# A change to a kernel

A Trainium2 kernel in Tile for eight cores. Each change is traced through the code before it is run; then its result is given, and at the end why.

## The inputs

From the reference program:

~~~python
kernel_name = 'mk_macaron_d1_jaxref_r4_d84acc'
~~~

The reference program's inputs, by name, type and shape, before any split over the cores:

~~~text
L0_attn_u: bfloat16 [2, 2048, 512]
L0_attn_W_in: bfloat16 [1160, 512]
L0_attn_conv_w: bfloat16 [640, 1, 4]
L0_attn_conv_b: bfloat16 [640]
L0_attn_W_out: bfloat16 [512, 512]
L0_attn_A_log: bfloat16 [8]
L0_attn_D_param: bfloat16 [8]
L0_attn_dt_bias: bfloat16 [8]
L0_ffn_W_up: bfloat16 [2048, 512]
L0_ffn_W_gate: bfloat16 [2048, 512]
L0_ffn_W_down: bfloat16 [512, 2048]
~~~

## The kernel

This version passes the check below.

~~~python
from contextlib import ExitStack
import ml_dtypes
import numpy as np
import concourse.bass as bass
from concourse import mybir
from concourse.libnrt import PhysicalAddress, get_dma_mask_from_physical, logical_to_physical_core_id
F32 = mybir.dt.float32
BF = mybir.dt.bfloat16
HF = mybir.dt.float16
ALU = mybir.AluOpType
ACTF = mybir.ActivationFunctionType
AX = mybir.AxisListType
GROUP = [list(range(8))]
LN_EPS = 1e-5
Q_EPS = 1e-8
def input_shard_spec():
    eight = ("core_a", "core_b", "hbm")
    return {
        "L0_attn_u": (None, eight, None),
        "L0_ffn_W_up": (eight, None),
        "L0_ffn_W_gate": (eight, None),
        "L0_attn_W_in": (eight, None),
        "L0_attn_W_out": (eight, None),
    }
def _tables():
    bf = ml_dtypes.bfloat16
    k, m = np.meshgrid(np.arange(128), np.arange(128), indexing="ij")
    triu = (k <= m).astype(np.float32)
    tril = (k > m).astype(np.float32)
    ones = np.ones((128, 128), np.float32)
    dupb = (k == m % 64).astype(np.float32)
    dupc = (k == 64 + m % 64).astype(np.float32)
    c16 = np.concatenate([tril, triu, ones], axis=1).astype(np.float16)
    cbf = np.concatenate([triu, dupb, dupc], axis=1).astype(bf)
    trep = np.repeat(triu[:, :, None], 16, axis=2).reshape(128, 2048).astype(np.float16)
    hot = np.zeros((16, 2, 4, 128), np.float32)
    for blk in range(2):
        for q in range(4):
            for h in range(2):
                hot[blk * 8 + 2 * q + h, blk, q, h * 64:h * 64 + 64] = 1.0
    hot = hot.reshape(16, 1024).astype(bf)
    per_core = np.zeros((8, 80), np.float32)
    for r in range(8):
        if r > 0:
            per_core[r, r - 1] = 1.0
        for s in range(8):
            per_core[r, 72 + s] = 0.0 if s < r else -1e30
            for u in range(8):
                per_core[r, 8 + s * 8 + u] = 1.0 if s < u < r else 0.0
    return c16, cbf, trep, hot, per_core
def kernel(tc, ins, outs):
    nc = tc.nc
    out = outs[0]
    c16_np, cbf_np, trep_np, hot_np, core_np = _tables()
    c16_d = nc.inline_tensor(c16_np, name="c16_table")
    cbf_d = nc.inline_tensor(cbf_np, name="cbf_table")
    trep_d = nc.inline_tensor(trep_np, name="trep_table")
    hot_d = nc.inline_tensor(hot_np, name="hot_table")
    core_d = nc.inline_tensor(core_np, name="core_table")
    def after(late, early):
        tc.add_manual_dep(late.ins, early.ins.name,
                          mybir.DependencyInfo(mybir.DependencyClass.Sync, mybir.DependencyReason.DATA), reason="order")
    def bc(ap, shape):
        return ap.to_broadcast(shape)
    es = ExitStack()
    with es:
        sb = es.enter_context(tc.sbuf_pool(name="persist", bufs=1))
        wk = es.enter_context(tc.sbuf_pool(name="work", bufs=3))
        w1 = es.enter_context(tc.sbuf_pool(name="work1", bufs=1))
        wk3 = es.enter_context(tc.sbuf_pool(name="work3", bufs=3))
        es.enter_context(tc.manual_schedule(engines={mybir.EngineType.PE, mybir.EngineType.Activation, mybir.EngineType.DVE, mybir.EngineType.Pool}))
        pu = es.enter_context(tc.psum_pool(name="pu", bufs=3))
        pm = es.enter_context(tc.psum_pool(name="pm", bufs=3))
        py = es.enter_context(tc.psum_pool(name="py", bufs=2))
        wu = sb.tile([128, 2, 512], BF, name="wu")
        wg = sb.tile([128, 2, 512], BF, name="wg")
        wd = sb.tile([128, 4, 8, 32], BF, name="wd")
        x0 = [sb.tile([128, 2, 512], BF, name=f"x0_{b}") for b in range(2)]
        idb_t = sb.tile([128, 128], BF, name="idb")
        idb = idb_t[:]
        u_in = ins["L0_attn_u"]
        nc.sync.dma_start(out=wu[:], in_=ins["L0_ffn_W_up"][:, :].rearrange("(t p) d -> p t d", p=128))
        nc.gpsimd.memset(idb, 0.0)
        nc.gpsimd.affine_select(out=idb, in_=idb, compare_op=ALU.not_equal, fill=1.0, base=0, pattern=[[-1, 128]], channel_multiplier=1)
        nc.sync.dma_start(out=wg[:], in_=ins["L0_ffn_W_gate"][:, :].rearrange("(t p) d -> p t d", p=128))
        nc.sync.dma_start(out=x0[0][:], in_=u_in[0].rearrange("(t p) d -> p t d", p=128))
        nc.sync.dma_start(out=x0[1][:], in_=u_in[1].rearrange("(t p) d -> p t d", p=128))
        w_in = ins["L0_attn_W_in"]
        wi = w1.tile([128, 2, 512], BF, name="wi", tag="AR")
        wo = w1.tile([64, 512], BF, name="wo", tag="Ed")
        nc.sync.dma_start(out=wi[:, 0, :], in_=w_in[0:128, :])
        nc.sync.dma_start(out=wi[0:18, 1, :], in_=w_in[127:145, :])
        nc.sync.dma_start(out=wo[:], in_=ins["L0_attn_W_out"][:, :])
        pid = nc.sync.partition_id()
        wd_v = ins["L0_ffn_W_down"][:, :].rearrange("(k p) (c j i) -> j k p c i", p=128, j=8, i=32)[bass.ds(pid, 1)]
        for k in range(4):
            nc.sync.dma_start(out=wd[:, k], in_=wd_v[:, k].rearrange("o p c i -> (o p) c i"))
        neg_half = sb.tile([128, 1], F32, name="neg_half")
        nc.gpsimd.memset(neg_half[:], -0.5)
        mean32 = sb.tile([128, 128], F32, name="mean32")
        nc.gpsimd.memset(mean32[:], 2.0 ** -21)
        onesr = sb.tile([1, 256], BF, name="onesr")
        nc.gpsimd.memset(onesr[:], 1.0)
        SBS = [[sb.tile([128, 4, 128], BF, name=f"SBS{b}{c}") for c in range(2)] for b in range(2)]
        for t in SBS[0] + SBS[1]:
            nc.gpsimd.memset(t[:], 0.0)
        part = sb.tile([128, 2, 3], F32, name="part")
        part2 = sb.tile([128, 3], F32, name="part2")
        nc.vector.memset(part[:, :, 2], Q_EPS * 2.0 ** 10)
        nc.vector.memset(part2[:, 2:3], Q_EPS * 2.0 ** 10)
        warm = sb.tile([128, 1], F32, name="warm")
        nc.scalar.activation(out=warm[:], in_=neg_half[:], func=ACTF.Silu)
        mm = nc.tensor.matmul
        def ln_stats(src, ti):
            st = wk3.tile([128, 6], F32, name="ln_st")
            mv = wk3.tile([128, 2], F32, name="ln_mv")
            rs = wk3.tile([128, 1], F32, name="ln_rs")
            nc.vector.bn_stats(st[:], src[:, ti, :])
            nc.vector.bn_aggr(mv[:], st[:])
            nc.vector.tensor_scalar(out=rs[:], in0=mv[:, 1:2], scalar1=LN_EPS, scalar2=None, op0=ALU.add)
            nc.gpsimd.tensor_tensor(out=rs[:], in0=rs[:], in1=neg_half[:], op=ALU.pow)
            return mv, rs
        def ln_norm(src, ti, stats):
            mv, rs = stats
            xn = wk3.tile([128, 512], BF, name="ln_xn")
            nc.vector.tensor_scalar(out=xn[:], in0=src[:, ti, :], scalar1=mv[:, 0:1], scalar2=rs[:],
                                    op0=ALU.subtract, op1=ALU.mult)
            return xn
        def ln_T(xn, ti, xnT):
            ps = pm.tile([128, 4, 128], BF, name="ps_m")
            for k in range(4):
                nc.tensor.transpose(ps[:, k, :], xn[:, k * 128:(k + 1) * 128], idb)
            nc.scalar.copy(out=xnT[:, :, ti * 128:(ti + 1) * 128], in_=ps[:])
        def ln_both(src):
            stats = [ln_stats(src, ti) for ti in range(2)]
            return [ln_norm(src, ti, stats[ti]) for ti in range(2)]
        W = [sb.tile([128, 8, 32, 8], BF, name=f"W{j}") for j in range(8)]
        DT = [sb.tile([128, 8, 512], BF, name=f"DT{a}") for a in range(2)]
        scl = sb.tile([128, 2], F32, name="scl")
        cout = sb.tile([128, 1], F32, name="cout")
        class Ffn:
            def __init__(self, xT, res, dst, hook=None, mid=None):
                self.xT, self.res, self.dst, self.hook, self.mid = xT, res, dst, hook, mid
                self.h = wk.tile([128, 16, 256], BF, name="h")
                self.todo = [(self.up, i) for i in range(16)] + [(self.down, i) for i in range(8)]
                self.pending = []
            def up(self, i):
                j, a = i // 2, i % 2
                ps = pu.tile([128, 2, 256], F32, name="ps_u")
                for g in range(2):
                    for k in range(4):
                        mm(ps[:, g, :], lhsT=W[j][:].rearrange("p r i m -> p (r i) m")[:, 128 * a:128 * a + 128, 4 * g + k],
                           rhs=self.xT[:, k, :], start=(k == 0), stop=(k == 3))
                def epi():
                    sl = wk3.tile([128, 256], BF, name="sl")
                    nc.scalar.activation(out=sl[:], in_=ps[:, 0, :], func=ACTF.Silu, scale=scl[:, 0:1])
                    nc.vector.tensor_tensor(out=self.h[:, i, :], in0=sl[:], in1=ps[:, 1, :], op=ALU.mult)
                return epi
            def down(self, i):
                ti, part4 = i // 4, i % 4
                if part4 == 0:
                    self.ps = pu.tile([128, 512], F32, name="ps_u")
                ps = self.ps
                for n in range(4 * part4, 4 * part4 + 4):
                    a, j = n // 8, n % 8
                    mm(ps[:], lhsT=self.h[:, 2 * j + a, ti * 128:(ti + 1) * 128], rhs=DT[a][:, j, :], start=(n == 0), stop=(n == 15))
                if part4 < 3:
                    return self.mid if i == 5 else None
                def epi():
                    nc.vector.scalar_tensor_tensor(out=self.dst[:, ti, :], in0=ps[:], scalar=cout[:], in1=self.res[:, ti, :],
                                                   op0=ALU.mult, op1=ALU.add)
                    if self.hook:
                        self.hook(ti)
                return epi
            def flush(self):
                while self.pending:
                    self.pending.pop(0)()
            def fill(self, n, hold=False):
                for _ in range(n):
                    if not self.todo:
                        break
                    f, i = self.todo.pop(0)
                    if f == self.down and i == 0:
                        self.flush()
                    new = f(i)
                    if not hold:
                        self.flush()
                    if new:
                        self.pending.append(new)
        wiS = sb.tile([128, 145, 4], BF, name="wiS")
        woS = sb.tile([128, 4, 64], BF, name="woS")
        WI = sb.tile([128, 8, 145, 4], BF, name="WI")
        WO = sb.tile([128, 8, 4, 64], BF, name="WO")
        WIv = WI[:].rearrange("p r i k -> p (r i) k")
        cwb = sb.tile([128, 5, 4], BF, name="cwb")
        cbr = sb.tile([1, 896], BF, name="cbr")
        hv = sb.tile([128, 3, 8], BF, name="hv")
        core = sb.tile([128, 80], F32, name="core")
        c16 = sb.tile([128, 384], HF, name="c16")
        cbf = sb.tile([128, 384], BF, name="cbf")
        trep = sb.tile([128, 128, 16], HF, name="trep")
        hot = sb.tile([16, 2, 4, 128], BF, name="hot")
        conv_b = ins["L0_attn_conv_b"]
        def row(ap):
            return ap.rearrange("(o f) -> o f", o=1)
        early = [
            (cwb[:], ins["L0_attn_conv_w"][:, :, :].rearrange("(f p) o j -> p f (o j)", p=128)),
            (hv[:, 0, :], ins["L0_attn_A_log"][:].partition_broadcast(128)),
            (hv[:, 1, :], ins["L0_attn_dt_bias"][:].partition_broadcast(128)),
            (hv[:, 2, :], ins["L0_attn_D_param"][:].partition_broadcast(128)),
            (cbf[:], cbf_d[:, :]),
        ]
        recp = sb.tile([128, 8, 6], F32, name="recp")
        recp2 = sb.tile([128, 8, 3], F32, name="recp2")
        thr = sb.tile([128, 2], F32, name="thr")
        sd = sb.tile([128, 1], F32, name="sd")
        junk = w1.tile([128, 1024], BF, name="junk", tag="Mm")
        for w, g, cut in ((wu, 0, 384), (wg, 1, 464)):
            flat = w[:].rearrange("p t d -> p (t d)")
            nc.vector.tensor_reduce(out=part[:, g, 0:1], in_=flat[:, 0:cut], axis=AX.X, op=ALU.add, apply_absolute_value=True)
            nc.scalar.activation(out=junk[:, cut:1024], in_=flat[:, cut:1024], func=ACTF.Abs, accum_out=part[:, g, 1:2])
        xnT = [sb.tile([128, 4, 256], BF, name=f"xnT{b}") for b in range(2)]
        qt = [sb.tile([128, 32, 8], BF, name=f"q{j}") for j in range(8)]
        qd = [sb.tile([128, 512], BF, name=f"qd{a}") for a in range(2)]
        x1 = [sb.tile([128, 2, 512], F32, name=f"x1_{b}") for b in range(2)]
        x2 = x1
        x3 = [sb.tile([128, 2, 512], BF, name=f"x3_{b}") for b in range(2)]
        x1stats = {}
        def hook1(b):
            def f(ti):
                x1stats[b, ti] = ln_stats(x1[b], ti)
            def mid():
                ln_T(ln_norm(x1[b], 0, x1stats[b, 0]), 0, xmTs[b])
            return f, mid
        F10 = Ffn(xnT[0], x0[0], x1[0], *hook1(0))
        def warm_up(n):
            ps = pu.tile([128, 512], F32, name="ps_u")
            for _ in range(n):
                mm(ps[:], lhsT=idb, rhs=wu[:, 0, :], start=True, stop=True)
        shared = [recp[:], recp2[:], WI[:], WO[:]] + [t[:] for t in W] + [t[:] for t in DT]
        pw = [py.tile([128, 8, 4, 32], BF, name="ps_y") for _ in range(2)]
        for w, p in ((wu, pw[0]), (wg, pw[1])):
            for t in range(2):
                for k in range(4):
                    nc.tensor.transpose(p[:, 4 * t:4 * t + 4, k, :], w[:, t, k * 128:(k + 1) * 128], idb)
        with tc.collective(replica_groups=GROUP, shared_outs=shared, sems=14) as cc:
            sems = list(cc.sems)
            def gather(dst, src, sem, pattern):
                n = cc.remote_dma_broadcast_einops(dst, src, remote_sem=sems[sem], repeat=pattern)
                cc.wait_inc(sems[sem], n, acquire=[dst])
            gather(recp[:], part[:].rearrange("p g k -> p (g k)"), 0, "R p f -> S p R f")
            stats0 = [ln_stats(x0[0], 0)]
            pwS = [w1.tile([128, 8, 4, 32], BF, name="pwS", tag=("rec", "snd_")[g]) for g in range(2)]
            def to_sbuf(t):
                for g in range(2):
                    nc.scalar.copy(out=pwS[g][:, 4 * t:4 * t + 4], in_=pw[g][:, 4 * t:4 * t + 4])
            to_sbuf(0)
            lsum = sb.tile([128, 4], F32, name="lsum")
            nc.scalar.activation(out=junk[:, 0:512], in_=x0[0][:, 1, :], func=ACTF.Identity, accum_out=lsum[:, 0:1])
            nc.gpsimd.tensor_scalar(out=lsum[:, 1:2], in0=lsum[:, 0:1], scalar1=-1.0 / 512, scalar2=None, op0=ALU.mult)
            nc.scalar.activation(out=junk[:, 0:512], in_=x0[0][:, 1, :], func=ACTF.Square, bias=lsum[:, 1:2], accum_out=lsum[:, 2:3])
            nc.gpsimd.tensor_scalar(out=lsum[:, 3:4], in0=lsum[:, 2:3], scalar1=1.0 / 512, scalar2=LN_EPS, op0=ALU.mult, op1=ALU.add)
            nc.gpsimd.tensor_tensor(out=lsum[:, 3:4], in0=lsum[:, 3:4], in1=neg_half[:], op=ALU.pow)
            to_sbuf(1)
            warm_up(2)
            ps0 = pm.tile([128, 48], F32, name="ps_m")
            mm(ps0[:], lhsT=mean32[:], rhs=recp[:].rearrange("p r k -> p (r k)"), start=True, stop=True)
            warm_up(4)
            nc.vector.tensor_reduce(out=thr[:], in_=ps0[:].rearrange("p (r g k) -> p g r k", r=8, k=3), axis=AX.XY, op=ALU.add)
            below = {}
            def below_of(j0, j1):
                for g in range(2):
                    a = w1.tile([128, j1 - j0, 4, 32], BF, name="qa", tag=("Ch", "xw")[g])
                    nc.vector.tensor_scalar(out=a[:], in0=pwS[g][:, j0:j1], scalar1=thr[:, g:g + 1], scalar2=0.0, op0=ALU.add, op1=ALU.is_lt)
                    for j in range(j0, j1):
                        below[g, j] = a[:, j - j0]
            def piece(j):
                for g in range(2):
                    last = nc.vector.scalar_tensor_tensor(out=qt[j][:, :, 4 * g:4 * g + 4].rearrange("p i k -> p k i"), in0=pwS[g][:, j],
                                                          scalar=thr[:, g:g + 1], in1=below[g, j], op0=ALU.is_gt, op1=ALU.subtract)
                gather(W[j][:], qt[j][:], 1 + j, "R p i m -> S p R i m")
                return last
            below_of(0, 1)
            piece(0)
            xn = [ln_norm(x0[0], 0, stats0[0])]
            ln_T(xn[0], 0, xnT[0])
            xn.append(wk3.tile([128, 512], BF, name="ln_xn"))
            nc.vector.tensor_scalar(out=xn[1][:], in0=x0[0][:, 1, :], scalar1=lsum[:, 1:2], scalar2=lsum[:, 3:4], op0=ALU.add, op1=ALU.mult)
            ln_T(xn[1], 1, xnT[0])
            ps = pm.tile([128, 4, 146], BF, name="ps_m")
            for k in range(4):
                nc.tensor.transpose(ps[:, k, 0:128], wi[:, 0, k * 128:(k + 1) * 128], idb)
                nc.tensor.transpose(ps[:, k, 128:146], wi[0:18, 1, k * 128:(k + 1) * 128], idb[0:18, 0:18])
            nc.scalar.copy(out=wiS[:, 0:128, :], in_=ps[:, :, 0:128].rearrange("p k i -> p i k"))
            nc.scalar.copy(out=wiS[:, 128:145, :], in_=ps[:, :, 129:146].rearrange("p k i -> p i k"))
            ps = pm.tile([128, 4, 64], BF, name="ps_m")
            for k in range(4):
                nc.tensor.transpose(ps[:, k, :], wo[:, k * 128:(k + 1) * 128], idb[0:64, 0:64])
            nc.scalar.copy(out=woS[:], in_=ps[:])
            below_of(1, 2)
            piece(1)
            nc.vector.tensor_scalar(out=scl[:], in0=thr[:], scalar1=2.0, scalar2=None, op0=ALU.mult)
            below_of(2, 4)
            piece(2)
            F10.fill(1)
            piece(3)
            below_of(4, 8)
            F10.fill(1)
            piece(4)
            F10.fill(1)
            wd_flat = wd[:].rearrange("p k c i -> p (k c i)")
            piece(5)
            F10.fill(1)
            nc.scalar.activation(out=junk[:, 0:512], in_=wd_flat[:, 0:512], func=ACTF.Abs, accum_out=part2[:, 0:1])
            F10.fill(1)
            nc.scalar.activation(out=junk[:, 512:1024], in_=wd_flat[:, 512:1024], func=ACTF.Abs, accum_out=part2[:, 1:2])
            gather(recp2[:], part2[:], 9, "R p f -> S p R f")
            piece(6)
            F10.fill(1)
            q7_done = piece(7)
            for dst, src in early:
                after(nc.sync.dma_start(out=dst, in_=src), q7_done)
            F10.fill(2)
            ps0 = pm.tile([128, 24], F32, name="ps_m")
            mm(ps0[:], lhsT=mean32[:], rhs=recp2[:].rearrange("p r k -> p (r k)"), start=True, stop=True)
            pwd = py.tile([128, 2, 512], BF, name="ps_y")
            for a in range(2):
                for k in range(4):
                    nc.tensor.transpose(pwd[:, a, k * 128:(k + 1) * 128], wd[:, k, 4 * a:4 * a + 4, :].rearrange("p c i -> p (c i)"), idb)
            nc.vector.tensor_reduce(out=sd[:], in_=ps0[:], axis=AX.X, op=ALU.add)
            nc.vector.tensor_tensor(out=cout[:], in0=scl[:, 1:2], in1=sd[:], op=ALU.mult)
            F10.fill(1)
            t = []
            for a in range(2):
                t.append(w1.tile([128, 512], BF, name="qa4", tag=("Ch", "xw")[a]))
                nc.vector.tensor_scalar(out=t[a][:], in0=pwd[:, a, :], scalar1=sd[:], scalar2=0.0, op0=ALU.add, op1=ALU.is_lt)
            for a in range(2):
                last_q = nc.vector.scalar_tensor_tensor(out=qd[a][:], in0=pwd[:, a, :], scalar=sd[:], in1=t[a][:],
                                                        op0=ALU.is_gt, op1=ALU.subtract)
                gather(DT[a][:], qd[a][:], 10 + a, "R p d -> S p R d")
                F10.fill(1)
            gather(WI[:], wiS[:], 12, "R p i k -> S p R i k")
            gather(WO[:], woS[:], 13, "R p f d -> S p R f d")
        F10.fill(1)
        stats0 = [ln_stats(x0[1], ti) for ti in range(2)]
        F10.fill(2)
        late = [
            (cbr[:, 0:512], row(conv_b[0:512])),
            (cbr[:, 640:704], row(conv_b[512:576])),
            (cbr[:, 704:768], row(conv_b[512:576])),
            (cbr[:, 768:832], row(conv_b[576:640])),
            (cbr[:, 832:896], row(conv_b[576:640])),
            (core[:], core_d[bass.ds(pid, 1), :].rearrange("o k -> (o k)").partition_broadcast(128)),
            (c16[:], c16_d[:, :]),
            (trep[:], trep_d[:, :].rearrange("p (t c) -> p t c", c=16)),
            (hot[:], hot_d[:, :].rearrange("p (b q m) -> p b q m", b=2, q=4)),
        ]
        for dst, src in late:
            after(nc.sync.dma_start(out=dst, in_=src), last_q)
        triub, dupb, dupc = (cbf[:, i * 128:(i + 1) * 128] for i in range(3))
        tril16, triu16, ones16 = (c16[:, i * 128:(i + 1) * 128] for i in range(3))
        A2 = sb.tile([128, 2, 8], F32, name="A2")
        dtb = sb.tile([128, 2, 8], F32, name="dtb")
        dg = sb.tile([128, 16, 128], BF, name="dg")
        dgB = sb.tile([128, 4, 128], BF, name="dgB")
        dgC = sb.tile([128, 4, 128], BF, name="dgC")
        Dcol = sb.tile([128, 4], BF, name="Dcol")
        cwf = cwb[:].rearrange("p f j -> p (f j)")
        for i in range(0, 16, 4):
            nc.gpsimd.tensor_tensor(out=dg[:, i:i + 4, :], in0=bc(idb.unsqueeze(1), [128, 4, 128]),
                                    in1=bc(cwf[:, i:i + 4].unsqueeze(2), [128, 4, 128]), op=ALU.mult)
        nc.gpsimd.tensor_tensor(out=dgB[:], in0=bc(dupb.unsqueeze(1), [128, 4, 128]),
                                in1=bc(cwf[:, 16:20].unsqueeze(2), [128, 4, 128]), op=ALU.mult)
        nc.gpsimd.tensor_tensor(out=dgC[:], in0=bc(dupc.unsqueeze(1), [128, 4, 128]),
                                in1=bc(cwf[:, 16:20].unsqueeze(2), [128, 4, 128]), op=ALU.mult)
        F10.fill(1)
        xn = [ln_norm(x0[1], ti, stats0[ti]) for ti in range(2)]
        F10.fill(2)
        cbc = sb.tile([128, 6], F32, name="cbc")
        halves = [(hh, slice(hh * 64, hh * 64 + 64)) for hh in range(2)]
        xmTs = [w1.tile([128, 4, 256], BF, name=f"xmT{b}") for b in range(2)]
        F10.fill(2)
        for ti in range(2):
            ln_T(xn[ti], ti, xnT[1])
        F10.fill(24)
        F10.flush()
        for hh, hs in halves:
            nc.vector.tensor_copy(out=Dcol[hs, :], in_=hv[hs, 2, :].rearrange("p (q h) -> p h q", h=2)[:, hh])
        for c in range(2):
            nc.scalar.activation(out=A2[:, c, :], in_=hv[:, 0, :], func=ACTF.Exp)
            nc.vector.tensor_copy(out=dtb[:, c, :], in_=hv[:, 1, :])
        nc.vector.tensor_scalar(out=A2[:], in0=A2[:], scalar1=-1.0, scalar2=None, op0=ALU.mult)
        def mixer(b, ffn, stats, lead):
            fill = ffn.fill
            xmT = xmTs[b]
            lead()
            fill(2)
            xn = ln_norm(x1[b], 1, stats[b, 1])
            fill(2)
            ln_T(xn, 1, xmT)
            fill(1)
            psd = pm.tile([128, 2, 8], F32, name="ps_m")
            for ti in range(2):
                for k in range(4):
                    mm(psd[:, ti, :], lhsT=xmT[:, k, ti * 128:(ti + 1) * 128], rhs=WIv[:, 1152:1160, k], start=(k == 0), stop=(k == 3))
            dt = w1.tile([128, 2, 8], F32, name="dt")
            nc.vector.tensor_tensor(out=dt[:], in0=psd[:], in1=dtb[:], op=ALU.add)
            nc.scalar.activation(out=dt[:], in_=dt[:], func=ACTF.Softplus)
            av = w1.tile([128, 16], F32, name="av")
            nc.vector.tensor_tensor(out=av[:], in0=dt[:].rearrange("p c h -> p (c h)"),
                                    in1=A2[:].rearrange("p c h -> p (c h)"), op=ALU.mult)
            ah = w1.tile([128, 16], HF, name="ah")
            nc.vector.tensor_scalar(out=ah[:], in0=av[:], scalar1=-30000.0, scalar2=None, op0=ALU.max)
            xr = w1.tile([128, 5, 260], BF, name="xr")
            AR = w1.tile([128, 128, 16], HF, name="AR", tag="AR")
            def proj(f):
                ps = pm.tile([128, 256], F32, name="ps_m")
                for k in range(4):
                    mm(ps[:], lhsT=WIv[:, 512 + 128 * f:640 + 128 * f, k], rhs=xmT[:, k, :], start=(k == 0), stop=(k == 3))
                nc.scalar.copy(out=xr[:, f, 3:259], in_=ps[:])
            for f in (4, 0, 1, 2):
                proj(f)
            psc = pm.tile([128, 56], F32, name="ps_m")
            a0, a1 = ah[:, 0:8], ah[:, 8:16]
            mm(psc[:, 0:16].rearrange("p (r h) -> p r h", r=2), lhsT=tril16, rhs=bc(a0.unsqueeze(1), [128, 2, 8]), start=True, stop=False)
            mm(psc[:, 16:24], lhsT=tril16, rhs=a1, start=False, stop=False)
            mm(psc[:, 24:40], lhsT=triu16, rhs=ah[:], start=False, stop=False)
            mm(psc[:, 40:56].rearrange("p (r h) -> p r h", r=2), lhsT=ones16, rhs=bc(a0.unsqueeze(1), [128, 2, 8]), start=False, stop=False)
            mm(psc[:, 0:8], lhsT=ones16, rhs=a1, start=False, stop=False)
            mm(psc[:, 40:48], lhsT=ones16, rhs=a1, start=False, stop=True)
            snd1 = w1.tile([128, 24], BF, name="snd1")
            nc.vector.memset(snd1[:, 15:16], 0.0)
            e0 = w1.tile([128, 4], BF, name="e0")
            l0 = w1.tile([128, 4], F32, name="l0")
            for hh, hs in halves:
                nc.vector.tensor_copy(out=snd1[hs, 16:24].bitcast(F32), in_=psc[hs, 40:48].rearrange("p (q h) -> p h q", h=2)[:, hh])
                nc.vector.tensor_copy(out=l0[hs], in_=psc[hs, 48:56].rearrange("p (q h) -> p h q", h=2)[:, hh])
            for c in range(2):
                cs = slice(8 * c, 8 * c + 8)
                nc.vector.tensor_tensor(out=AR[:, :, cs], in0=trep[:, :, cs], in1=bc(ah[:, cs].unsqueeze(1), [128, 128, 8]), op=ALU.mult)
            proj(3)
            w3 = w1.tile([128, 3, 8], F32, name="w3")
            ecs = w1.tile([128, 16], BF, name="ecs")
            nc.scalar.activation(out=w3[:].rearrange("p c h -> p (c h)"), in_=psc[:, 0:24], func=ACTF.Exp)
            nc.scalar.activation(out=ecs[:], in_=psc[:, 24:40], func=ACTF.Exp)
            nc.scalar.activation(out=e0[:], in_=l0[:], func=ACTF.Exp)
            nc.vector.tensor_copy(out=snd1[:, 0:15].rearrange("p (f j) -> p f j", f=5), in_=xr[:, :, 256:259])
            rec1 = w1.tile([128, 8, 24], BF, name="rec1")
            with tc.collective(replica_groups=GROUP, shared_outs=[rec1[:]], sems=1) as cc:
                n = cc.remote_dma_broadcast_einops(rec1[:], snd1[:], remote_sem=cc.sems[0], repeat="R p f -> S p R f")
                cc.wait_inc(cc.sems[0], n, acquire=[rec1[:]])
            nc.vector.tensor_tensor(out=w3[:, 0:2], in0=w3[:, 0:2], in1=bc(dt[:, 0:1, :], [128, 2, 8]), op=ALU.mult)
            nc.vector.tensor_tensor(out=w3[:, 2:3], in0=w3[:, 2:3], in1=dt[:, 1:2, :], op=ALU.mult)
            sz = w1.tile([128, 4, 256], BF, name="sz")
            psz = []
            for i in range(2):
                ps = pm.tile([128, 2, 256], F32, name="ps_m")
                for f in range(2):
                    for k in range(4):
                        mm(ps[:, f, :], lhsT=WIv[:, 256 * i + 128 * f:256 * i + 128 * f + 128, k], rhs=xmT[:, k, :], start=(k == 0), stop=(k == 3))
                nc.scalar.copy(out=sz[:, 2 * i:2 * i + 2, :], in_=ps[:])
            pse = pm.tile([16, 128], BF, name="ps_m")
            nc.tensor.transpose(pse[:], ecs[:], idb)
            ecT = w1.tile([16, 128], BF, name="ecT")
            nc.vector.tensor_copy(out=ecT[:], in_=pse[:])
            hm = w1.tile([128, 15, 8], F32, name="hm")
            nc.vector.tensor_tensor(out=hm[:], in0=rec1[:, :, 0:15].rearrange("p r f -> p f r"),
                                    in1=bc(core[:, 0:8].unsqueeze(1), [128, 15, 8]), op=ALU.mult)
            hs3 = w1.tile([128, 15], F32, name="hs3")
            nc.vector.tensor_reduce(out=hs3[:], in_=hm[:], axis=AX.X, op=ALU.add)
            nc.vector.tensor_copy(out=xr[:, :, 0:3], in_=hs3[:].rearrange("p (f j) -> p f j", f=5))
            Ed = w1.tile([128, 2, 8, 128], BF, name="Ed")
            fill(1, hold=True)
            for g in range(4):
                if g == 2:
                    fill(1, hold=True)
                ps = pm.tile([128, 4, 128], F32, name="ps_m")
                mm(ps[:], lhsT=tril16, rhs=AR[:, :, 4 * g:4 * g + 4].rearrange("p t c -> p c t"), start=True, stop=True)
                nc.scalar.activation(out=Ed[:, g // 2, (g % 2) * 4:(g % 2) * 4 + 4, :], in_=ps[:], func=ACTF.Exp)
            lT = rec1[:].rearrange("p s f -> p (s f)").bitcast(F32).rearrange("p (s f) -> p s f", s=8)[:, :, 8:12]
            tw = w1.tile([128, 8, 4, 8], F32, name="tw")
            nc.vector.tensor_tensor(out=tw[:], in0=bc(core[:, 8:72].rearrange("p (s u) -> p s u", s=8).unsqueeze(2), [128, 8, 4, 8]),
                                    in1=bc(lT.rearrange("p u q -> p q u").unsqueeze(1), [128, 8, 4, 8]), op=ALU.mult)
            lw = w1.tile([128, 8, 4], F32, name="lw")
            nc.vector.tensor_reduce(out=lw[:], in_=tw[:], axis=AX.X, op=ALU.add)
            nc.vector.tensor_tensor(out=lw[:], in0=lw[:], in1=bc(core[:, 72:80].unsqueeze(2), [128, 8, 4]), op=ALU.add)
            lwb = w1.tile([128, 8, 4], BF, name="lwb")
            nc.scalar.activation(out=lwb[:], in_=lw[:], func=ACTF.Exp)
            xf = w1.tile([128, 4, 256], BF, name="xf")
            xt = w1.tile([128, 2, 512], BF, name="xt")
            xv = xt[:].rearrange("p c (h d) -> p c h d", d=64)
            Bt = w1.tile([128, 2, 128], BF, name="Bt")
            bcf = w1.tile([128, 2, 256], BF, name="bcf")
            xw = w1.tile([128, 3, 512], BF, name="xw")
            xdt = w1.tile([128, 2, 8, 64], BF, name="xdt")
            def weigh(i, c):
                nc.vector.tensor_tensor(out=xw[:, i].rearrange("p (h d) -> p h d", d=64), in0=xv[:, c],
                                        in1=bc(w3[:, i, :].unsqueeze(2), [128, 8, 64]), op=ALU.mult)
            for pair in range(3):
                ps = pm.tile([128, 2, 256], F32, name="ps_m")
                for i in range(2):
                    for j in range(4):
                        tap = dg[:, 4 * (2 * pair + i) + j, :] if pair < 2 else (dgB, dgC)[i][:, j, :]
                        mm(ps[:, i, :], lhsT=tap, rhs=xr[:, min(2 * pair + i, 4), j:j + 256], start=(j == 0), stop=(j == 3))
                for i in range(2):
                    f = 2 * pair + i
                    nc.scalar.activation(out=xf[:, f, :] if pair < 2 else bcf[:, i, :], in_=ps[:, i, :], func=ACTF.Silu, bias=cbc[:, f:f + 1])
                if pair == 1:
                    ffn.flush()
            Cd = bcf[:, 1, :]
            fill(1)
            for c in range(2):
                ps = pm.tile([128, 512], BF, name="ps_m")
                for f in range(4):
                    nc.tensor.transpose(ps[:, f * 128:(f + 1) * 128], xf[:, f, c * 128:(c + 1) * 128], idb)
                nc.scalar.copy(out=xt[:, c, :], in_=ps[:])
                weigh(2 * c, c)
                nc.gpsimd.tensor_tensor(out=xdt[:, c], in0=xv[:, c], in1=bc(dt[:, c, :].unsqueeze(2), [128, 8, 64]), op=ALU.mult)
            ps = pm.tile([128, 2, 128], BF, name="ps_m")
            for c in range(2):
                nc.tensor.transpose(ps[:, c, :], bcf[:, 0, c * 128:(c + 1) * 128], idb)
            nc.scalar.copy(out=Bt[:], in_=ps[:])
            xD = w1.tile([128, 4, 256], BF, name="xD")
            nc.gpsimd.tensor_tensor(out=xD[:], in0=xf[:], in1=bc(Dcol[:].unsqueeze(2), [128, 4, 256]), op=ALU.mult)
            fill(1)
            snd = w1.tile([128, 64, 4], BF, name="snd")
            ps = pm.tile([128, 512], F32, name="ps_m")
            mm(ps[:], lhsT=Bt[:, 0, :], rhs=xw[:, 0, :], start=True, stop=False)
            mm(ps[:], lhsT=Bt[:, 1, :], rhs=xw[:, 2, :], start=False, stop=True)
            psv = ps[:].rearrange("p (q h d) -> p h d q", h=2, d=64)
            nc.vector.tensor_copy(out=snd[0:64], in_=psv[0:64, 0])
            nc.scalar.copy(out=snd[64:128], in_=psv[64:128, 1])
            nc.scalar.activation(out=sz[:], in_=sz[:], func=ACTF.Silu)
            rec = w1.tile([128, 8, 256], BF, name="rec")
            with tc.collective(replica_groups=GROUP, shared_outs=[rec[:]], sems=1) as cc:
                n = cc.remote_dma_broadcast_einops(rec[:], snd[:].rearrange("p d q -> p (d q)"), remote_sem=cc.sems[0],
                                                   repeat="R p f -> S p R f")
                cc.wait_inc(cc.sems[0], n, acquire=[rec[:]])
            weigh(1, 0)
            Gm = w1.tile([128, 2, 128], BF, name="Gm")
            Mm = w1.tile([128, 2, 8, 128], BF, name="Mm")
            ps = pm.tile([128, 2, 128], F32, name="ps_m")
            for c in range(2):
                cslc = slice(c * 128, c * 128 + 128)
                mm(ps[:, c, :], lhsT=bcf[0:64, 0, cslc], rhs=bcf[0:64, 1, cslc], start=True, stop=True)
            nc.vector.tensor_tensor(out=Gm[:], in0=ps[:], in1=bc(triub.unsqueeze(1), [128, 2, 128]), op=ALU.mult)
            fill(1)
            ps = pm.tile([128, 512], F32, name="ps_m")
            mm(ps[:], lhsT=Bt[:, 0, :], rhs=xw[:, 1, :], start=True, stop=True)
            P1 = w1.tile([128, 64, 4], F32, name="P1")
            psv = ps[:].rearrange("p (q h d) -> p h d q", h=2, d=64)
            for hh, hs in halves:
                nc.scalar.copy(out=P1[hs], in_=psv[hs, hh])
            for c in range(2):
                nc.vector.tensor_tensor(out=Mm[:, c], in0=Ed[:, c], in1=bc(Gm[:, c, :].unsqueeze(1), [128, 8, 128]), op=ALU.mult)
            fill(1)
            Ch = w1.tile([128, 2, 4, 128], BF, name="Ch")
            for c in range(2):
                ps = pm.tile([128, 4, 128], F32, name="ps_m")
                for q in range(4):
                    mm(ps[:, q, :], lhsT=hot[:, c, q, :], rhs=ecT[:], start=True, stop=True)
                nc.vector.tensor_tensor(out=Ch[:, c], in0=ps[:],
                                        in1=bc(Cd[:, c * 128:c * 128 + 128].unsqueeze(1), [128, 4, 128]), op=ALU.mult)
            fill(1)
            yq = []
            for i in range(2):
                ps = py.tile([128, 2, 256], F32, name="ps_y")
                for qq in range(2):
                    q = 2 * i + qq
                    for c in range(2):
                        for hh, hs in halves:
                            mm(ps[hs, qq, c * 128:(c + 1) * 128], lhsT=xdt[:, c, 2 * q + hh, :], rhs=Mm[:, c, 2 * q + hh, :],
                               start=(qq == 0 and c == 0), stop=False)
                yq.append(ps)
                fill(1)
            ts = w1.tile([128, 8, 64, 4], BF, name="ts", tag="Mm")
            nc.vector.tensor_tensor(out=ts[:], in0=rec[:].rearrange("p s (d q) -> p s d q", q=4),
                                    in1=bc(lwb[:].unsqueeze(2), [128, 8, 64, 4]), op=ALU.mult)
            t4 = w1.tile([128, 4, 64, 4], BF, name="t4", tag="xw")
            nc.vector.tensor_tensor(out=t4[:], in0=ts[:, 0:4], in1=ts[:, 4:8], op=ALU.add)
            fill(1)
            t2 = w1.tile([128, 2, 64, 4], BF, name="t2")
            nc.vector.tensor_tensor(out=t2[:], in0=t4[:, 0:2], in1=t4[:, 2:4], op=ALU.add)
            Si = w1.tile([128, 64, 4], BF, name="Si")
            nc.vector.tensor_tensor(out=Si[:], in0=t2[:, 0], in1=t2[:, 1], op=ALU.add)
            S1 = w1.tile([128, 64, 4], BF, name="S1")
            nc.vector.tensor_tensor(out=S1[:], in0=Si[:], in1=bc(e0[:].unsqueeze(1), [128, 64, 4]), op=ALU.mult)
            for hh, hs in halves:
                nc.scalar.copy(out=SBS[b][0][hs, :, hh * 64:hh * 64 + 64], in_=Si[hs].rearrange("p d q -> p q d"))
                nc.vector.tensor_tensor(out=SBS[b][1][hs, :, hh * 64:hh * 64 + 64], in0=S1[hs].rearrange("p d q -> p q d"),
                                        in1=P1[hs].rearrange("p d q -> p q d"), op=ALU.add)
            fill(2)
            yg = w1.tile([128, 4, 256], BF, name="yg")
            for i in range(2):
                for qq in range(2):
                    q = 2 * i + qq
                    for c in range(2):
                        mm(yq[i][:, qq, c * 128:(c + 1) * 128], lhsT=SBS[b][c][:, q, :], rhs=Ch[:, c, q, :],
                           start=False, stop=(qq == 1 and c == 1))
                nc.vector.tensor_tensor(out=yg[:, 2 * i:2 * i + 2, :], in0=yq[i][:], in1=xD[:, 2 * i:2 * i + 2, :], op=ALU.add)
                nc.vector.tensor_tensor(out=yg[:, 2 * i:2 * i + 2, :], in0=yg[:, 2 * i:2 * i + 2, :], in1=sz[:, 2 * i:2 * i + 2, :], op=ALU.mult)
            fill(1)
            x2stats, xn = [], []
            for ti in range(2):
                ps = pu.tile([128, 512], F32, name="ps_u")
                for f in range(4):
                    mm(ps[:], lhsT=yg[:, f, ti * 128:(ti + 1) * 128], rhs=WO[:, :, f, :], start=(f == 0), stop=(f == 3))
                nc.vector.tensor_tensor(out=x2[b][:, ti, :], in0=ps[:], in1=x1[b][:, ti, :], op=ALU.add)
                if ti == 1:
                    xn.append(ln_norm(x2[b], 0, x2stats[0]))
                x2stats.append(ln_stats(x2[b], ti))
                fill(1)
            ln_T(xn[0], 0, xfT[b])
            fill(1)
            xn.append(ln_norm(x2[b], 1, x2stats[1]))
            fill(1)
            ln_T(xn[1], 1, xfT[b])
        def emit_out(b, ti):
            ev = wk.tile([128, 8, 512], BF, name="ev", tag="h")
            with tc.collective(replica_groups=GROUP, shared_outs=[ev[:]], sems=1) as cc:
                n = cc.remote_dma_broadcast_einops(ev[:], x3[b][:, ti, :], remote_sem=cc.sems[0], repeat="R p f -> S p R f")
                cc.wait_inc(cc.sems[0], n, acquire=[ev[:]])
            nc.sync.dma_start(out=out[b].rearrange("(r t p) d -> t p r d", r=8, t=2)[ti], in_=ev[:])
        xfT = [sb.tile([128, 4, 256], BF, name=f"xfT{b}") for b in range(2)]
        F11 = Ffn(xnT[1], x0[1], x1[1], *hook1(1))
        def lead0():
            ps = pm.tile([128, 6], F32, name="ps_m")
            for i, col in enumerate((0, 128, 256, 384, 640, 768)):
                mm(ps[:, i:i + 1], lhsT=cbr[:, col:col + 128], rhs=onesr[:, 0:1], start=True, stop=True)
            nc.vector.tensor_copy(out=cbc[:], in_=ps[:])
        mixer(0, F11, x1stats, lead0)
        F11.fill(24)
        F11.flush()
        F20 = Ffn(xfT[0], x2[0], x3[0], lambda ti: emit_out(0, ti))
        mixer(1, F20, x1stats, lambda: None)
        F20.fill(24)
        F20.flush()
        class LastFfn(Ffn):
            def down(self, i):
                ti, half, part2 = i // 4, (i // 2) % 2, i % 2
                cs = slice(half * 256, half * 256 + 256)
                if part2 == 0:
                    self.ps = pu.tile([128, 256], F32, name="ps_u")
                ps = self.ps
                for n in range(8 * part2, 8 * part2 + 8):
                    a, j = n // 8, n % 8
                    mm(ps[:], lhsT=self.h[:, 2 * j + a, ti * 128:(ti + 1) * 128], rhs=DT[a][:, j, cs], start=(n == 0), stop=(n == 15))
                if part2 == 0:
                    return None
                def epi():
                    nc.vector.scalar_tensor_tensor(out=self.dst[:, ti, cs], in0=ps[:], scalar=cout[:], in1=self.res[:, ti, cs],
                                                   op0=ALU.mult, op1=ALU.add)
                    self.hook(ti, half)
                return epi
        evs = {}
        def to_rank0(ti, half):
            cs = slice(half * 256, half * 256 + 256)
            ev = evs[ti]
            dst = ev[:, :, cs]
            sem = cc.sems[2 * ti + half]
            for arm in tc.SwitchCoreId([mybir.EngineType.Pool], n=512):
                rank = arm.logical % 8
                first = arm.logical - rank
                def phys(r):
                    return logical_to_physical_core_id(first + r, arm.node_id_4)
                to = PhysicalAddress.from_phys(phys(0), node_id=arm.node_id_4)
                cc.remote_dma(ev[:, rank, cs], x3[1][:, ti, cs], remote_sem=sem, pid=to.pnc, routing_id=to.rid,
                              dma_engine_mask=get_dma_mask_from_physical(arm.pa.phys, to.phys))
                if rank == 0:
                    n = sum(bin(get_dma_mask_from_physical(phys(r), to.phys)).count("1") for r in range(8))
                    cc.wait_inc(sem, n, acquire=[dst])
            nc.sync.dma_start(out=out[1].rearrange("(r t p) d -> t p r d", r=8, t=2)[ti][:, :, cs], in_=dst)
        F21 = LastFfn(xfT[1], x2[1], x3[1], to_rank0)
        F21.fill(8)
        for ti in range(2):
            evs[ti] = wk.tile([128, 8, 512], BF, name="ev", tag="h")
            nc.gpsimd.memset(evs[ti][:], 0.0)
        F21.fill(8)
        with tc.collective(replica_groups=GROUP, shared_outs=[evs[0][:], evs[1][:]], sems=4) as cc:
            F21.fill(24)
            F21.flush()
~~~

## The check

Each version is built for the chip and then run in the instruction-level simulator with its race detector on. The run must end, and the outputs must be finite and agree with the reference within bounds. A version can fail by a data race, a semaphore race, a deadlock, NaN or inf, wrong values, a read of memory that it has not written, or a refusal by the build. The simulator fills memory that was never written with NaN and refuses most reads of bytes that still belong to an earlier tile. Tile gives a tile its slot at its first write; tiles of one tag take their slots in the order in which the code first writes them, while other ready work may be reordered; a deadlock over slots is found when the kernel is built.

## Change 1, to the kernel above

~~~diff
--- before.py
+++ after.py
@@ -393,12 +393,33 @@
         def mixer(b, ffn, stats, lead):
             fill = ffn.fill
             xmT = xmTs[b]
+            xr = w1.tile([128, 5, 260], BF, name="xr")
+            AR = w1.tile([128, 128, 16], HF, name="AR", tag="AR")
+            psz = [py.tile([128, 2, 256], F32, name="ps_y") for _ in range(2)]
+            sz = w1.tile([128, 4, 256], BF, name="sz")
+            def proj_x(ti):
+                ps = pm.tile([128, 4, 128], F32, name="ps_m")
+                for f in range(4):
+                    for k in range(4):
+                        mm(ps[:, f, :], lhsT=WIv[:, 512 + 128 * f:640 + 128 * f, k], rhs=xmT[:, k, ti * 128:ti * 128 + 128],
+                           start=(k == 0), stop=(k == 3))
+                return ps
+            def proj_z(ti):
+                for f in range(4):
+                    for k in range(4):
+                        mm(psz[f // 2][:, f % 2, ti * 128:ti * 128 + 128], lhsT=WIv[:, 128 * f:128 * f + 128, k],
+                           rhs=xmT[:, k, ti * 128:ti * 128 + 128], start=(k == 0), stop=(k == 3))
             lead()
-            fill(2)
+            fill(1)
             xn = ln_norm(x1[b], 1, stats[b, 1])
-            fill(2)
+            ps = proj_x(0)
+            nc.scalar.copy(out=xr[:, 0:4, 3:131], in_=ps[:])
+            ffn.flush()
+            nc.scalar.activation(out=warm[:], in_=neg_half[:], func=ACTF.Softplus)
+            proj_z(0)
+            fill(1, hold=True)
             ln_T(xn, 1, xmT)
-            fill(1)
+            fill(1, hold=True)
             psd = pm.tile([128, 2, 8], F32, name="ps_m")
             for ti in range(2):
                 for k in range(4):
@@ -406,20 +427,22 @@
             dt = w1.tile([128, 2, 8], F32, name="dt")
             nc.vector.tensor_tensor(out=dt[:], in0=psd[:], in1=dtb[:], op=ALU.add)
             nc.scalar.activation(out=dt[:], in_=dt[:], func=ACTF.Softplus)
+            nc.scalar.activation(out=warm[:], in_=neg_half[:], func=ACTF.Exp)
+            ps = pm.tile([128, 256], F32, name="ps_m")
+            for k in range(4):
+                mm(ps[:], lhsT=WIv[:, 1024:1152, k], rhs=xmT[:, k, :], start=(k == 0), stop=(k == 3))
+            nc.vector.tensor_copy(out=xr[:, 4, 3:259], in_=ps[:])
             av = w1.tile([128, 16], F32, name="av")
             nc.vector.tensor_tensor(out=av[:], in0=dt[:].rearrange("p c h -> p (c h)"),
                                     in1=A2[:].rearrange("p c h -> p (c h)"), op=ALU.mult)
             ah = w1.tile([128, 16], HF, name="ah")
             nc.vector.tensor_scalar(out=ah[:], in0=av[:], scalar1=-30000.0, scalar2=None, op0=ALU.max)
-            xr = w1.tile([128, 5, 260], BF, name="xr")
-            AR = w1.tile([128, 128, 16], HF, name="AR", tag="AR")
-            def proj(f):
-                ps = pm.tile([128, 256], F32, name="ps_m")
-                for k in range(4):
-                    mm(ps[:], lhsT=WIv[:, 512 + 128 * f:640 + 128 * f, k], rhs=xmT[:, k, :], start=(k == 0), stop=(k == 3))
-                nc.scalar.copy(out=xr[:, f, 3:259], in_=ps[:])
-            for f in (4, 0, 1, 2):
-                proj(f)
+            def decays(c):
+                cs = slice(8 * c, 8 * c + 8)
+                nc.vector.tensor_tensor(out=AR[:, :, cs], in0=trep[:, :, cs], in1=bc(ah[:, cs].unsqueeze(1), [128, 128, 8]), op=ALU.mult)
+            decays(0)
+            ps = proj_x(1)
+            nc.vector.tensor_copy(out=xr[:, 0:4, 131:259], in_=ps[:])
             psc = pm.tile([128, 56], F32, name="ps_m")
             a0, a1 = ah[:, 0:8], ah[:, 8:16]
             mm(psc[:, 0:16].rearrange("p (r h) -> p r h", r=2), lhsT=tril16, rhs=bc(a0.unsqueeze(1), [128, 2, 8]), start=True, stop=False)
@@ -435,10 +458,6 @@
             for hh, hs in halves:
                 nc.vector.tensor_copy(out=snd1[hs, 16:24].bitcast(F32), in_=psc[hs, 40:48].rearrange("p (q h) -> p h q", h=2)[:, hh])
                 nc.vector.tensor_copy(out=l0[hs], in_=psc[hs, 48:56].rearrange("p (q h) -> p h q", h=2)[:, hh])
-            for c in range(2):
-                cs = slice(8 * c, 8 * c + 8)
-                nc.vector.tensor_tensor(out=AR[:, :, cs], in0=trep[:, :, cs], in1=bc(ah[:, cs].unsqueeze(1), [128, 128, 8]), op=ALU.mult)
-            proj(3)
             w3 = w1.tile([128, 3, 8], F32, name="w3")
             ecs = w1.tile([128, 16], BF, name="ecs")
             nc.scalar.activation(out=w3[:].rearrange("p c h -> p (c h)"), in_=psc[:, 0:24], func=ACTF.Exp)
@@ -449,16 +468,9 @@
             with tc.collective(replica_groups=GROUP, shared_outs=[rec1[:]], sems=1) as cc:
                 n = cc.remote_dma_broadcast_einops(rec1[:], snd1[:], remote_sem=cc.sems[0], repeat="R p f -> S p R f")
                 cc.wait_inc(cc.sems[0], n, acquire=[rec1[:]])
+            decays(1)
             nc.vector.tensor_tensor(out=w3[:, 0:2], in0=w3[:, 0:2], in1=bc(dt[:, 0:1, :], [128, 2, 8]), op=ALU.mult)
             nc.vector.tensor_tensor(out=w3[:, 2:3], in0=w3[:, 2:3], in1=dt[:, 1:2, :], op=ALU.mult)
-            sz = w1.tile([128, 4, 256], BF, name="sz")
-            psz = []
-            for i in range(2):
-                ps = pm.tile([128, 2, 256], F32, name="ps_m")
-                for f in range(2):
-                    for k in range(4):
-                        mm(ps[:, f, :], lhsT=WIv[:, 256 * i + 128 * f:256 * i + 128 * f + 128, k], rhs=xmT[:, k, :], start=(k == 0), stop=(k == 3))
-                nc.scalar.copy(out=sz[:, 2 * i:2 * i + 2, :], in_=ps[:])
             pse = pm.tile([16, 128], BF, name="ps_m")
             nc.tensor.transpose(pse[:], ecs[:], idb)
             ecT = w1.tile([16, 128], BF, name="ecT")
@@ -470,7 +482,6 @@
             nc.vector.tensor_reduce(out=hs3[:], in_=hm[:], axis=AX.X, op=ALU.add)
             nc.vector.tensor_copy(out=xr[:, :, 0:3], in_=hs3[:].rearrange("p (f j) -> p f j", f=5))
             Ed = w1.tile([128, 2, 8, 128], BF, name="Ed")
-            fill(1, hold=True)
             for g in range(4):
                 if g == 2:
                     fill(1, hold=True)
@@ -508,6 +519,7 @@
                 if pair == 1:
                     ffn.flush()
             Cd = bcf[:, 1, :]
+            proj_z(1)
             fill(1)
             for c in range(2):
                 ps = pm.tile([128, 512], BF, name="ps_m")
@@ -520,6 +532,8 @@
             for c in range(2):
                 nc.tensor.transpose(ps[:, c, :], bcf[:, 0, c * 128:(c + 1) * 128], idb)
             nc.scalar.copy(out=Bt[:], in_=ps[:])
+            for i in range(2):
+                nc.scalar.activation(out=sz[:, 2 * i:2 * i + 2, :], in_=psz[i][:], func=ACTF.Silu)
             xD = w1.tile([128, 4, 256], BF, name="xD")
             nc.gpsimd.tensor_tensor(out=xD[:], in0=xf[:], in1=bc(Dcol[:].unsqueeze(2), [128, 4, 256]), op=ALU.mult)
             fill(1)
@@ -530,7 +544,6 @@
             psv = ps[:].rearrange("p (q h d) -> p h d q", h=2, d=64)
             nc.vector.tensor_copy(out=snd[0:64], in_=psv[0:64, 0])
             nc.scalar.copy(out=snd[64:128], in_=psv[64:128, 1])
-            nc.scalar.activation(out=sz[:], in_=sz[:], func=ACTF.Silu)
             rec = w1.tile([128, 8, 256], BF, name="rec")
             with tc.collective(replica_groups=GROUP, shared_outs=[rec[:]], sems=1) as cc:
                 n = cc.remote_dma_broadcast_einops(rec[:], snd[:].rearrange("p d q -> p (d q)"), remote_sem=cc.sems[0],
@@ -599,7 +612,7 @@
                            start=False, stop=(qq == 1 and c == 1))
                 nc.vector.tensor_tensor(out=yg[:, 2 * i:2 * i + 2, :], in0=yq[i][:], in1=xD[:, 2 * i:2 * i + 2, :], op=ALU.add)
                 nc.vector.tensor_tensor(out=yg[:, 2 * i:2 * i + 2, :], in0=yg[:, 2 * i:2 * i + 2, :], in1=sz[:, 2 * i:2 * i + 2, :], op=ALU.mult)
-            fill(1)
+            fill(2)
             x2stats, xn = [], []
             for ti in range(2):
                 ps = pu.tile([128, 512], F32, name="ps_u")
@@ -611,9 +624,8 @@
                 x2stats.append(ln_stats(x2[b], ti))
                 fill(1)
             ln_T(xn[0], 0, xfT[b])
-            fill(1)
             xn.append(ln_norm(x2[b], 1, x2stats[1]))
-            fill(1)
+            fill(3)
             ln_T(xn[1], 1, xfT[b])
         def emit_out(b, ti):
             ev = wk.tile([128, 8, 512], BF, name="ev", tag="h")
~~~

### Trace

**Step 1. The hunks in order.**
- Mixer head: `xr`, `AR`, `psz` (two `py` tiles, tag `ps_y`) and `sz` are created early. `proj_x(ti)` uses one `pm` tile [128,4,128] F32; `proj_z(ti)` writes half the columns of both `psz` tiles.
- Lead part: fills go from 2, 2, 1 to 1, 1 held, 1 held. Added are `proj_x(0)` with an ACT copy, a flush, a Softplus on `warm`, and `proj_z(0)`.
- After `dt`: an Exp on `warm`, the block-4 projection copied by DVE, `decays(0)`, and `proj_x(1)` copied by DVE. `proj` and its calls go.
- The AR loop and `proj(3)` go. `decays(1)` comes after the first collective. The old `psz` block goes.
- One `fill(1, hold=True)` before the Ed loop goes. `proj_z(1)` comes after the conv, and Silu now reads `psz` directly into `sz`. The old in-place Silu goes.
- Tail fills change: 1 to 2, and 1+1 to a single 3 after the second `ln_norm`.

**Step 2. Is every column of `xr` written before it is read?** `xr[:, 0:4, 3:131]` comes from `proj_x(0)`, `xr[:, 0:4, 131:259]` from `proj_x(1)`, and `xr[:, 4, 3:259]` from the block-4 projection, whose weights `1024:1152` equal 512+128·4. The first reader is `snd1[:, 0:15]`, taking `256:259` of all five blocks, and all three writes stand above it. The conv reads `j:j+256` for j=0..3, so columns 0..258. Columns 0..2 come from `hs3` before the conv, and column 259 is never read. Shapes are [128,4,128] on both sides of each `proj_x` copy. Block f uses weights 512+128f, as before. Closed.

**Step 3. Does `proj_x(0)` find its half of `xmT`?** It reads columns 0:128 only. For b=0, `mid` of F10 wrote them through `ln_T(..., 0, xmTs[b])`, returned at down i=5 and popped at i=6; `F10.fill(24)` and `F10.flush()` stand before the mixer. For b=1 the same holds if F11 still reaches i=5. Its mixer fills, counted with the new numbers, are 1, held 2, 3, 4, then 5 (after `proj_z(1)`), 6, 7, 8, 9, 10, 11, 12, 14, 16, 17, 18, 21. That is sixteen ups and downs 0..4. `F11.fill(24)` then runs 5, 6, 7 and pops `mid` at 6, before `mixer(1, ...)`. `mid` needs `x1stats[1, 0]`, set when the epilogue of down 3 is popped at down 4. Closed. The later `ln_T(xn, 1, xmT)` writes columns 128:256, which neither early projection touches.

**Step 4. Can the held fills exhaust `pu`?** Three slots. `fill(1)` leaves [u0], `ffn.flush()` empties it, and the two held fills give [u1, u2]. At g == 2 a third gives [u1, u2, u3]. Slots of u0, u1, u2 are the three; u3 needs u0's, and u0's epilogue was flushed on ACT and DVE earlier in program order. At pair 1 `ffn.flush()` pops all three, and u4 comes after that. No other `pu` tile is requested between. The `sl` tag has three slots and each is consumed by the following multiply. No cycle.

**Step 5. `py`: psz against yq.** Two slots. `psz[0]` and `psz[1]` are first written by `proj_z(0)`, and their last reads are the two Silu activations after the Bt copy. `yq` tiles are first written later, in the same order, and the PE waits for ACT instructions that depend on `proj_z(1)`, already issued. In the second mixer `psz` waits for the `yg` additions of the first, also earlier. Before the first mixer the slots held `pw` and `pwd`, whose readers lie in the setup. No PE instruction waits on something issued behind it.

**Step 6. Written-bits in `psz`.** Each tile is [128,2,256] F32 = 2048 bytes, one bank. `proj_z(0)` with f=0 writes columns 0..127 over k=0..3, completing that group; f=1 then starts columns 256..383 in the same bank. The Trainium skill's PSUM page says a `first_mm` clears bits over the whole bank but not data. So would a finished sum be lost? Only a group still open would lose its sum, and here each k loop finishes before the next start. `proj_z(1)` later starts columns 128..255 and 384..511, leaving the first halves' data in place. The same reasoning covers `proj_x`: four sequential groups in 4·128·4 = 2048 bytes. When `yq` takes the bank, its `start=(qq == 0 and c == 0)` for each half of the partitions clears the stale bits before the other columns are written.

**Step 7. Is `sz` the right data?** Old weights were `256 * i + 128 * f`, landing at `sz` block 2i+f. New: f=0..3 at `128 * f` into `psz[f // 2][:, f % 2]`, and `sz[:, 2 * i:2 * i + 2]` takes `psz[i]`. Same map. The token halves are 0:128 and 128:256 from `xmT`, the second after `ln_T(xn, 1, xmT)`. Silu now sees F32 instead of a bf16 rounding. The only reader, `yg`, comes later.

**Step 8. `pm` order.** Three slots: proj_x(0), ln_T, psd, block 4, proj_x(1), psc, pse. Each tile's readers on ACT or DVE are issued before the third following tile is written; psc's last ACT reads (`w3`, `ecs`) precede pse. ACT, DVE and PE keep program order through `manual_schedule`. Fine.

**Step 9. AR and decays.** `decays(0)` needs `ah` and `trep`, both written above it. `decays(1)` fills columns 8:16 before the Ed loop, where g=0,1 read 0:8 and g=2,3 read 8:16. Tag AR goes wi, AR, AR; the first write is still in `decays(0)`, and wi's transposes and the earlier Ed matmuls are behind it. Created earlier but written later, the tile holds nothing until then.

**Step 10. Operands and names.** `warm` and `neg_half` are [128,1] F32 in SBUF, with `neg_half` set to -0.5; Softplus and Exp are already used on ACT. Both writes to `warm` are on ACT, and nothing reads it. DVE copies take one PSUM input each. bf16 starts at column 3 or 131 are element-aligned in SBUF. No call to the removed `proj` remains, and no new SBUF tile is added.

**Step 11. Tail fills and statistics slots.** `ln_mv` and `ln_rs` have three slots. The order in the first mixer is x1[0,0], x1[0,1], x2[0], x2[1], then x1[1,0] in the flush at down 4. x2[1] is read by `ln_norm(x2[b], 1, ...)`, now before `fill(3)`, and x1[0,1] was read at the head. `ln_xn` likewise has few live tiles. In the second mixer F20's down 3 epilogue calls `emit_out(0, 0)` inside `fill(3)`, at item 21, as it was at item 21 before; the `h` tag order is unchanged, and the collectives stay in one order on all cores. The WO tile in `pu` coexists with an open `self.ps`: two slots plus at most one. Closed.

**Step 12. Weighing.** No fault was followed to an end. The riskiest access is the long stay of `psz` in both `py` slots with sums finished at different times; it closes at `nc.scalar.activation(out=sz[:, 2 * i:2 * i + 2, :], in_=psz[i][:], func=ACTF.Silu)`, which stands after `proj_z(1)` and before the first `yq` matmul. The forecast is that the version should pass.

Verdict before the run: it passes the check (chance of passing: 91 in 100).

### Result

The version passed the check.

## Why change 1 passed

A near version deadlocked:

~~~text
concourse.bass_interp.DeadlockException: Deadlock detected!
Tile ps_u_879 (needed by I-880, InstMatmult from kernel.py::152) is waiting for a slot of tag 'ps_u' (without tag= or offset=, a tile's tag is its name) of pool 'pu' (bufs=3); all of that tag's slots are held by ps_u_759, ps_u_774, ps_u_864.
If the tiles on a line above must be live at the same time, raise bufs= for their tag or give some of them another tag.
Core 0, ins I-881, InstMatmult from kernel.py::152 deadlocked waiting for instruction I-880, InstMatmult from kernel.py::152 to start in instruction I-881
[cut]
~~~

From that version to this one:

~~~diff
--- before.py
+++ after.py
@@ -483,5 +483,4 @@
             nc.vector.tensor_copy(out=xr[:, :, 0:3], in_=hs3[:].rearrange("p (f j) -> p f j", f=5))
             Ed = w1.tile([128, 2, 8, 128], BF, name="Ed")
-            fill(1, hold=True)
             for g in range(4):
                 if g == 2:
~~~

The tightest place is pool `pu`, with `bufs=3`. A held `fill` issues an up-projection on the tensor engine but leaves its epilogue, the only reader of that `ps_u` tile, in `pending`.

In the passing version the `ffn.flush()` after `proj_x(0)` empties `pending`. The two held fills around `ln_T(xn, 1, xmT)` then leave two tiles, and the one at `g == 2` makes three. All slots are full, but the next flush, at `pair == 1`, comes before any further `ps_u` request.

The near version still had `fill(1, hold=True)` before the Ed loop, so the fill at `g == 2` asked for a fourth. The message says so: `ps_u_879` waits while `ps_u_759`, `ps_u_774` and `ps_u_864` hold every slot. These are likely the three earlier held tiles; the message does not name the fills. Under `manual_schedule` the releasing epilogues stand behind the conv activations, whose matmuls follow the stuck one on the tensor engine. The cycle closes.

The rule comes from the message and the code: a slot returns only after its tile's readers, and here at most three tiles may be pending between flushes. The kernel before the change kept the pre-Ed fill safely because its earlier fills were not held; only one tile was pending on arrival.

The trace in hindsight. The forecast was right. Step 4 decided it: it counted [u1, u2, u3] against three slots and placed "u4 comes after that", behind the flush at pair 1. Recounted, one tile is popped by the early flush, then two held fills and the one at `g == 2` give three, so the count holds with nothing spare. It did not say that a fourth held fill would deadlock.

Step 3's sequence recounts to 21 items, sixteen ups and downs 0..4, and step 11's item 21 also agrees. The run settles in the simulator the doubts on `psz` in both `py` slots and on the split projections. For the chip, step 6 rests on the PSUM page: `first_mm` clears bits and not data.

To carry over. When a change turns ordinary fills into held ones or moves a flush, count the pending PSUM tiles between consecutive flushes against `bufs`, including held fills further down that the edit might leave in place.
